# A change to a kernel

A Trainium2 kernel in raw Bass. Each change is traced through the code before it is run; then its result is given, and at the end why.

## The inputs

From the reference program:

~~~python
kernel_name = 'mk_gnn_resnorm_d4_gnn_r16_9bc49c'
~~~

The reference program's inputs, by name, type and shape:

~~~text
x: float32 [3125, 128]
src: int32 [50000]
dst: int32 [50000]
edge_attr_128: float32 [50000, 128]
edge_weight: float32 [50000]
L0_gnn_W1: float32 [128, 128]
L0_gnn_b1: float32 [128]
L0_gnn_W2: float32 [128, 128]
L0_gnn_b2: float32 [128]
L0_gnn_W3: float32 [128, 128]
L0_gnn_b3: float32 [128]
L1_gnn_weight_l: float32 [128, 128]
L1_gnn_weight_r: float32 [128, 128]
L1_gnn_att: float32 [1, 4, 32]
L1_gnn_bias: float32 [128]
L2_gnn_W_f: float32 [384, 128]
L2_gnn_b_f: float32 [128]
L2_gnn_W_s: float32 [384, 128]
L2_gnn_b_s: float32 [128]
L3_gnn_conv_W: float32 [10, 128, 128]
L3_gnn_conv_b: float32 [10, 128]
L3_gnn_ln_g: float32 [10, 128]
L3_gnn_ln_b: float32 [10, 128]
L3_gnn_res_W: float32 [128, 128]
L3_gnn_res_b: float32 [128]
L3_gnn_res_g: float32 [128]
L3_gnn_res_beta: float32 [128]
~~~

## The kernel

This version passes the check below. Parts that the changes do not touch are left out, as marked.

~~~python
import numpy as np
import concourse.bass as bass
from concourse import mybir
F32 = mybir.dt.float32
I32 = mybir.dt.int32
BF16 = mybir.dt.bfloat16
F32R = mybir.dt.float32r
ALU = mybir.AluOpType
ACT = mybir.ActivationFunctionType
AX = mybir.AxisListType
N = 3125
E = 50000
D = 128
T = 125
# ... lines 15 to 17 left out
EB = 512
PARTS = 3
# ... lines 20 to 34 left out
class Semaphores:
    def __init__(self, nc):
        self.nc, self.taken, self.c, self.stages = nc, [], {}, 0
    def take(self, name):
        self.taken.append(self.nc.alloc_semaphore(name))
        return self.taken[-1]
# ... lines 41 to 88 left out
def edge_lanes(nc, c, d, x_src, x_dst, x_w, x, columns):
    from contextlib import ExitStack
    with ExitStack() as ctx:
# ... lines 92 to 96 left out
        before = c["h_t"][0:ER, 2 * EC:3 * EC].bitcast(I32)
        step = c["h_t"][0:ER, 3 * EC:4 * EC + 1]
        ramp_i = c["h_t"][:, 2400:3040].bitcast(I32)
        spare = columns[:, 1, :, :].rearrange("p s c -> p (s c)")
# ... lines 101 to 132 left out
        earlier = c["dinv_b"][:, 2560:2688]
# ... lines 134 to 150 left out
         s_lt, s_tab, s_p, s_lx, s_xt, s_xc, s_q, s_k) = (c["sems"].take("lanes_" + n) for n in names)
        s_gl = [c["sems"].take(f"lanes_gathered_{k}") for k in range(GC)]
        s_fix = c["sems"].take("lanes_made_local")
# ... lines 154 to 361 left out
         s_af, s_ao, s_t6, s_mb, s_mk, s_d, s_v, s_in, s_rt, s_n, s_t, s_c, s_po, s_of) = (c["sems"].take("build_" + n) for n in names)
# ... lines 363 to 599 left out
        "sems": Semaphores(nc),
# ... lines 601 to 603 left out
        "pair_src": sb("pair_src", [128, KP], I32), "pair_dst": sb("pair_dst_local", [128, KP]),
# ... lines 605 to 614 left out
HEADS, HF = 4, 32
# ... lines 616 to 627 left out
PQ = 4
FILLERS = 6
KP = NU + NS - 1
KP += -KP % 32
NPB = KP // PQ
# ... lines 633 to 635 left out
class EdgePath:
# ... lines 637 to 646 left out
        self.after = sb("pairs_up_to_tile", [NS - 1, 1])
# ... lines 648 to 663 left out
            c["sems"].take("path_" + n) for n in names)
# ... lines 665 to 750 left out
    def vector(self, dve, n):
        c, ps, vec, breaks = self.c, self.ps, self.nc.vector, self.breaks
# ... lines 753 to 775 left out
        if n == 6:
# ... lines 777 to 779 left out
            vec.tensor_copy(c["pair_src"][:, :], ps[:, 0, 0:KP]).then_inc(self.s_dl, 1)
# ... lines 781 to 806 left out
class Layers:
    def __init__(self, nc, c, ctx, tag, weights, vectors, norm, ring=None):
        sb, _ = scope(nc, ctx)
# ... lines 810 to 814 left out
        self.rows = sb(tag + "_vector_rows", [self.nv * L, D])
# ... lines 816 to 821 left out
    def take_weights(self):
        self.s_w = self.c["sems"].take(self.tag + "_weights_loaded")
    def take(self):
        self.s_a = [self.c["sems"].take(f"{self.tag}_adjacency_loaded_{k}") for k in range(2)]
    def make_ring(self, nc, ctx):
        sb, _ = scope(nc, ctx)
        self.ring = sb(self.tag + "_adjacency", [128, 2, NS, BW])
        self.take()
        self.s_first = [self.c["sems"].take(f"{self.tag}_first_adjacency_loaded_{k}") for k in range(FIRST_PARTS)]
# ... lines 831 to 833 left out
    def load_layer(self, eng, l):
        eng.dma_start(self.w[:, l, :], self.weights[l]).then_inc(self.s_w, 16)
        for r, v in enumerate(self.vectors):
            eng.dma_start(self.rows[r * self.L + l:r * self.L + l + 1, :], v[l].unsqueeze(0)).then_inc(self.s_w, 16)
# ... lines 838 to 840 left out
    def begin_ring(self, eng, d):
        for k, sem in enumerate(self.s_first):
# ... lines 843 to 851 left out
class NormTail:
    def __init__(self, nc, c, ctx, tag, other, work):
        sb, _ = scope(nc, ctx)
# ... lines 855 to 858 left out
        (self.s_t, self.s_c, self.s_sq, self.s_vr, self.s_ln, self.s_dv, self.s_o, self.s_e) = (c["sems"].take(f"{tag}_{n}") for n in (
# ... lines 860 to 872 left out
    def scalar(self, act, j):
# ... lines 874 to 882 left out
        self.nc.scalar.activation(sq, self.variance[:, 0:n], ACT.Ln, bias=self.eps[:, 0:1]).then_inc(self.s_ln, 1)
        act.wait_ge(self.s_ln, j + 1)
        self.nc.scalar.activation(sq, sq, ACT.Exp, scale=-0.5).then_inc(self.s_dv, 1)
# ... lines 886 to 892 left out
class NormHead:
    def __init__(self, nc, c, tag):
        self.nc, self.c = nc, c
        (self.s_t, self.s_c, self.s_sq, self.s_vr, self.s_ln, self.s_dv, self.s_o) = (c["sems"].take(f"{tag}_{n}") for n in (
# ... lines 897 to 905 left out
    def tensor_variance(self, pe, j):
        n = SPANS[j][1]
        pe.wait_ge(self.s_sq, j + 1)
        if j >= 2:
            pe.wait_ge(self.s_ln, j - 1)
# ... lines 911 to 917 left out
    def scalar_deviation(self, act, j):
        sq = self.sq[j % 2][:, 0:SPANS[j][1]]
        act.wait_ge(self.s_vr, j + 1)
        self.nc.scalar.activation(sq, self.variance[j % 2][:, 0:SPANS[j][1]], ACT.Ln, bias=self.eps[:, 0:1]).then_inc(self.s_ln, 1)
        act.wait_ge(self.s_ln, j + 1)
        self.nc.scalar.activation(sq, sq, ACT.Exp, scale=-0.5).then_inc(self.s_dv, 1)
# ... lines 924 to 932 left out
class NodesNorm:
    def __init__(self, nc, c, ctx, other, out):
        sb, _ = scope(nc, ctx)
        self.nc, self.c, self.other, self.out = nc, c, other, out
        self.t = sb("norm_work", [128, 2, BW])
        self.rows = sb("out_nodes", [T, 2, WIDE, D])
# ... lines 939 to 941 left out
        self.scale = sb("out_deviation", [T, 2, WIDE])
        (self.s_t, self.s_tt, self.s_m, self.s_c, self.s_sq, self.s_v, self.s_ln, self.s_dv, self.s_o) = (c["sems"].take(f"out_{n}") for n in (
            "sum_ready", "tiles_turned", "features_summed", "tiles_centred", "squares_ready", "squares_summed", "log_ready", "deviation_ready", "tiles_scaled"))
        self.s_st = [c["sems"].take(f"out_stored_{k}") for k in range(2)]
# ... lines 946 to 959 left out
    def scalar(self, act, j):
        rows, _, k = self.tiles(j)
# ... lines 962 to 964 left out
        self.nc.scalar.activation(self.sq[:, 0:k, :], rows, ACT.Square).then_inc(self.s_sq, 1)
# ... lines 966 to 968 left out
        self.nc.scalar.activation(self.scale[:, j % 2, 0:k], self.spread[:, j % 2, 0:k], ACT.Ln, bias=self.eps[0:T, 0:1], scale=1.0 / D).then_inc(self.s_ln, 1)
        act.wait_ge(self.s_ln, j + 1)
        self.nc.scalar.activation(self.scale[:, j % 2, 0:k], self.scale[:, j % 2, 0:k], ACT.Exp, scale=-0.5).then_inc(self.s_dv, 1)
# ... lines 972 to 974 left out
    def vector(self, dve, j):
        rows, turned, k = self.tiles(j)
        vec = self.nc.vector
# ... lines 978 to 982 left out
        vec.scalar_tensor_tensor(rows, self.total[:, j % 2, 0:k].unsqueeze(2).to_broadcast([T, k, D]), -1.0 / D, turned, ALU.mult, ALU.add).then_inc(self.s_c, 1)
        dve.wait_ge(self.s_sq, j + 1)
        if j >= 2:
            dve.wait_ge(self.s_ln, j - 1)
        vec.tensor_reduce(self.spread[:, j % 2, 0:k], self.sq[:, 0:k, :], AX.X, ALU.add).then_inc(self.s_v, 1)
        dve.wait_ge(self.s_dv, j + 1)
        vec.tensor_tensor(rows, rows, self.scale[:, j % 2, 0:k].unsqueeze(2).to_broadcast([T, k, D]), ALU.mult).then_inc(self.s_o, 1)
    def store(self, sp, j):
        s0, k = READY[j][0], len(READY[j])
        sp.wait_ge(self.s_o, j + 1)
        for r in SPREAD:
            sp.dma_start(self.out[s0 * T:(s0 + k) * T, :].rearrange("(s r) f -> r s f", r=T)[r, :, :], self.rows[r, j % 2, 0:k, :]).then_inc(self.s_st[j % 2], 16)
# ... lines 995 to 997 left out
class TablesTail:
    def __init__(self, nc, c, d, ctx, norm, weights, rows, room, path):
        sb, _ = scope(nc, ctx)
        self.nc, self.c, self.norm, self.weights, self.rows, self.table = nc, c, norm, weights, rows, d["h_r"]
# ... lines 1002 to 1005 left out
        self.s_w, self.s_m, self.s_p, self.s_r, self.s_c = (c["sems"].take("gat_" + n) for n in (
            "weights_loaded", "tiles_multiplied", "parts_ready", "rest_ready", "sources_copied"))
        self.s_st = [c["sems"].take(f"gat_sources_stored_{k}") for k in range(2)]
# ... lines 1009 to 1023 left out
    def scalar(self, act, j):
        s0, n = READY[j][0], len(READY[j])
        act.wait_ge(self.s_m, 2 * j + 1)
        self.nc.scalar.copy(self.rows[:, 0, s0:s0 + n, :], self.target[:, 0:n, :]).then_inc(self.s_p, 1)
        for p in (1, 2):
            act.wait_ge(self.s_r, 2 * j + p)
            self.nc.scalar.copy(self.rows[:, p, s0:s0 + n, :], self.rest[:, 0:n, :]).then_inc(self.s_p, 1)
    def vector(self, dve, j):
# ... lines 1032 to 1037 left out
        self.nc.vector.tensor_tensor(self.rest[:, 0:n, :], self.target[:, 0:n, :], self.rows[:, 0, s0:s0 + n, :], ALU.subtract).then_inc(self.s_r, 1)
        dve.wait_ge(self.s_p, 3 * j + 2)
        self.nc.vector.tensor_tensor(self.rest[:, 0:n, :], self.rest[:, 0:n, :], self.rows[:, 1, s0:s0 + n, :], ALU.subtract).then_inc(self.s_r, 1)
# ... lines 1041 to 1048 left out
class Residual:
    FROM, EVERY = 8, 3
    def __init__(self, nc, c, ctx, l):
# ... lines 1052 to 1057 left out
        (self.s_y, self.s_sq, self.s_vr, self.s_ln, self.s_dv, self.s_nm, self.s_o, self.s_x) = (c["sems"].take("identity_" + n) for n in (
# ... lines 1059 to 1078 left out
    def scalar_squares(self, act, n):
        k = self.at(n + 1)
        if k is not None:
# ... lines 1082 to 1085 left out
            self.nc.scalar.activation(self.sq[:, 0:cols], self.ps[:, 0:cols], ACT.Square, bias=self.row[0]).then_inc(self.s_sq, 1)
    def scalar_deviation(self, act, n):
        k = self.at(n)
        if k is not None:
            sq = self.sq[:, 0:SPANS[k][1]]
            act.wait_ge(self.s_vr, k + 1)
            self.nc.scalar.activation(sq, self.variance[:, 0:SPANS[k][1]], ACT.Ln, bias=self.eps[:, 0:1]).then_inc(self.s_ln, 1)
            act.wait_ge(self.s_ln, k + 1)
            self.nc.scalar.activation(sq, sq, ACT.Exp, scale=-0.5).then_inc(self.s_dv, 1)
    def scalar_gelu(self, act, n):
        k = self.at(n)
        if k is not None:
            c0, cols = SPANS[k]
            act.wait_ge(self.s_nm, k + 1)
            self.nc.scalar.activation(self.sum[:, c0:c0 + cols], self.normed[:, 0:cols], ACT.Gelu, bias=self.row[2], scale=self.row[1]).then_inc(self.s_o, 1)
# ... lines 1101 to 1112 left out
def gcn_layers(nc, c, d, ly, tail, path=None, branch=None, nodes=None, tables=None, head=None):
# ... lines 1114 to 1116 left out
    with ExitStack() as ctx:
# ... lines 1118 to 1137 left out
        (s_hm, s_hs, s_bs, s_br, s_cs, s_vt, s_bm, s_vec, s_sq, s_vr, s_dv, s_nm, s_ln, s_out, s_e) = (
            c["sems"].take(f"{tag}_{n}") for n in names)
        s_mr, s_lo = c["sems"].take(f"{tag}_mean_weights_ready"), c["sems"].take(f"{tag}_squares_split")
# ... lines 1141 to 1177 left out
        def _(pe):
# ... lines 1179 to 1183 left out
            nc.tensor.transpose(vp[:, 0:nv * L], ly.rows[:, :], c["ident"][0:nv * L, 0:nv * L]).then_inc(s_vt, 1)
# ... lines 1185 to 1263 left out
        def _(act):
# ... lines 1265 to 1277 left out
            for n, (l, b, c0, cols) in enumerate(blocks):
                row = [vecs[:, r * L + l:r * L + l + 1] for r in range(nv)]
                yk = y[:, n % Y, 0:cols]
                if not norm:
                    act.wait_ge(s_br, n + 1)
                    nc.scalar.activation(c["h_t"][:, c0:c0 + cols], yk, ACT.Relu, bias=row[0]).then_inc(s_out, 1)
# ... lines 1284 to 1291 left out
                nc.scalar.activation(sq[:, 0:cols], yk, ACT.Square, bias=row[0]).then_inc(s_sq, 1)
# ... lines 1293 to 1297 left out
                nc.scalar.activation(sq[:, 0:cols], mp[:, 1, 0:cols], ACT.Ln, bias=eps[:, 0:1]).then_inc(s_ln, 1)
                act.wait_ge(s_ln, n + 1)
                nc.scalar.activation(sq[:, 0:cols], sq[:, 0:cols], ACT.Exp, scale=-0.5).then_inc(s_dv, 1)
                act.wait_ge(s_nm, n + 1)
                nc.scalar.activation(c["h_t"][:, c0:c0 + cols], yb[:, 0:cols], ACT.Gelu, bias=row[2], scale=row[1]).then_inc(s_out, 1)
# ... lines 1303 to 1307 left out
        def _(dve):
# ... lines 1309 to 1328 left out
            def scale(l, b):
# ... lines 1330 to 1393 left out
HOLD = BEHIND + 6
def attention(nc, c, d, att, rows, acc, meanwhile):
    from contextlib import ExitStack
    with ExitStack() as ctx:
        sb, pb = scope(nc, ctx)
        HW = HF + 1
# ... lines 1400 to 1408 left out
        xj = sb("source_rows", [128, HOLD, PQ, D])
# ... lines 1410 to 1412 left out
        oh = sb("att_node_onehot", [128, 4, PQ, T])
# ... lines 1414 to 1430 left out
        scale = sb("carried_scale", [T, HEADS])
        msg = sb("messages", [128, 2, PQ, HEADS, HW])
        p_z = pb("score_terms_psum", [128, 2, 512])
# ... lines 1434 to 1436 left out
        p_a = pb("pair_sum_psum", [128, 2, 512])
# ... lines 1438 to 1442 left out
        (s_in, s_ps, s_at, s_fs, s_fr, s_cl, s_oht, s_far, s_oh, s_z, s_lo, s_u, s_s, s_sc, s_T, s_up, s_lt, s_r, s_rc, s_rn, s_bd,
         s_fl, s_dp, s_c, s_cc, s_hf, s_tp, s_d, s_k, s_kk, s_sl, s_x, s_w, s_wc, s_msg, s_A, s_rs, s_O, s_hv) = (c["sems"].take("att_" + n) for n in names)
        s_g = [c["sems"].take(f"att_sources_gathered_{k}") for k in range(HOLD)]
        s_dr = [c["sems"].take(f"att_node_rows_loaded_{k}") for k in range(4)]
        s_bk = [c["sems"].take(f"att_breaks_loaded_{k}") for k in range(3)]
# ... lines 1448 to 1455 left out
        def _(pool):
            for b in range(NPB):
                if b >= HOLD:
                    pool.wait_ge(s_msg, b - HOLD + 1)
                for q in range(PQ):
                    pool.indirect_dma_start(xj[:, b % HOLD, q, :], None, d["h_r"],
                                            bass.IndirectOffsetOnAxis(ap=c["pair_src"][:, b * PQ + q:b * PQ + q + 1], axis=0)).then_inc(s_g[b % HOLD], 16)
            for b in range(NPB - HOLD, NPB):
                pool.wait_ge(s_g[b % HOLD], 16 * PQ * (b // HOLD + 1))
            for s0, n in GROUPS:
                pool.wait_ge(s_O, min(NU + s0 + n, KP))
# ... lines 1467 to 1491 left out
        def _(pe):
            def terms(b):
                tile = four(nc, pe, c["pair_tile"], b, NS - 1)
                pe.wait_ge(s_oht, b + 1)
                pe.wait_ge(s_g[b % HOLD], 16 * PQ * (b // HOLD + 1))
                if b >= 2:
                    pe.wait_ge(s_u, b - 1)
                for q in range(PQ):
                    o = p_z[:, b % 2, q * 128:(q + 1) * 128]
                    nc.tensor.matmul(o, xj[:, b % HOLD, q, :], c["ident"][:, :], start=True, stop=False, is_transpose=True)
                    for p in range(PARTS):
                        m = nc.tensor.matmul(o, rows[:, p, bass.ds(tile[q], 1), :].rearrange("r o f -> r (o f)"), oht[:, b % 2, q * 128:(q + 1) * 128],
                                             start=False, stop=p == PARTS - 1)
                m.then_inc(s_z, 1)
# ... lines 1506 to 1528 left out
            def weights(s):
# ... lines 1530 to 1533 left out
                if s >= 1:
                    pe.wait_ge(s_wc, PER_SB * s)
                    pe.wait_ge(s_msg, PER_SB * s)
                nc.tensor.transpose(p_w[:, 0:NL], wt[:, :], c["ident"][0:NL, 0:NL]).then_inc(s_w, 1)
            def keep_busy(b):
                s = b // PER_SB
                if s >= 2:
                    pe.wait_ge(s_sc, s - 1)
                for _ in range(FILLERS):
                    nc.tensor.matmul(p_s[:, s % 2, 128:512], rows[:, 0, 0, :], rows[:, 0, 0:3, :].rearrange("r s f -> r (s f)"), start=True, stop=True)
            def scatter(b):
                pe.wait_ge(s_msg, b + 1)
                pe.wait_ge(s_oh, b + 1)
                if b >= LATE:
                    pe.wait_ge(s_O, PQ * (b - 1))
                elif b >= 1:
                    pe.wait_ge(s_O, PQ * b)
                for q in range(PQ):
                    m = nc.tensor.matmul(sums(b)[0:T, q // 2, (q % 2) * SW:(q % 2 + 1) * SW], oh[:, b % 4, q, :],
                                         msg[:, b % 2, q, :, :].rearrange("p h f -> p (h f)"), start=True, stop=True)
                m.then_inc(s_A, 1)
# ... lines 1555 to 1557 left out
            for i in range(NPB + BEHIND + 1):
# ... lines 1559 to 1566 left out
                if 1 <= i < NPB:
                    keep_busy(i - 1)
                if 1 <= i <= NPB:
# ... lines 1570 to 1572 left out
                if i < NPB:
                    terms(i)
        @block.scalar
        def _(act):
            nc.scalar.preload_act_table_set(LOG_EXP)
            def copy_weights(b):
                act.wait_ge(s_w, b // PER_SB + 1)
                if b >= 1:
                    act.wait_ge(s_msg, b)
                if b >= 2:
                    act.wait_ge(s_A, b - 1)
                r = b % PER_SB * PQ
                nc.scalar.copy(msg[:, b % 2, :, :, HF:HW].rearrange("p q h o -> p q (h o)"), p_w[:, 0:NL].rearrange("p (h j) -> p j h", h=HEADS)[:, r:r + PQ, :]
                               ).then_inc(s_wc, 1)
            def onehots(b):
                if b >= 1:
                    act.wait_ge(s_oh, b)
                for q in range(PQ):
                    k = b * PQ + q
                    i = nc.scalar.activation(far[:, q, :], c["ramp"][:, 0:T], ACT.Abs, bias=c["pair_dst"][:, k:k + 1], scale=-1.0)
                i.then_inc(s_far, 1)
                act.wait_ge(s_far, b + 1)
                if b >= 4:
                    act.wait_ge(s_A, b - 3)
                nc.scalar.activation(oh[:, b % 4, :, :], far[:, :, :], ACT.Relu, bias=1.0, scale=-1.0).then_inc(s_oh, 1)
            def sloped(b):
                act.wait_ge(s_z, b + 1)
                if b >= 2:
                    act.wait_ge(s_u, b - 1)
                nc.scalar.activation(low[:, b % 2, :], p_z[:, b % 2, :], ACT.Copy, scale=SLOPE).then_inc(s_lo, 1)
# ... lines 1603 to 1614 left out
            def share(s):
# ... lines 1616 to 1618 left out
                nc.scalar.activation(keep[:, :], drop[:, :], ACT.Exp).then_inc(s_k, 1)
            def exponents(s):
# ... lines 1621 to 1623 left out
                nc.scalar.activation(wt[:, :], df[:, :], ACT.Exp).then_inc(s_x, 1)
            nc.scalar.activation(acc[:, :, :, :].rearrange("r w s f -> r (w s f)"), c["ramp"][0:T, 0:1].to_broadcast([T, 2 * NS * SW]), ACT.Copy, scale=0.0
                                 ).then_inc(s_cl, 1)
            act.wait_ge(s_ps, 1)
            for i in range(NPB + BEHIND):
# ... lines 1629 to 1634 left out
                if 1 <= i <= NPB:
# ... lines 1636 to 1638 left out
                if 0 <= i - BEHIND + AHEAD < NPB:
# ... lines 1640 to 1642 left out
            nc.scalar.activation(c["h_t"][:, :], c["ramp"][:, 0:1].to_broadcast([128, N]), ACT.Copy, scale=0.0)
        @block.vector
        def _(dve):
# ... lines 1646 to 1659 left out
            def onehots_t(b):
                dve.wait_ge(s_dr[b % 4], 16 * (b // 4 + 1))
                if b >= 2:
                    dve.wait_ge(s_z, b - 1)
                vec.tensor_scalar(oht[:, b % 2, :], dr[0:T, b % 4, :], c["lane"][0:T, 0:1], None, ALU.is_equal).then_inc(s_oht, 1)
            def leaky(b):
# ... lines 1666 to 1668 left out
                vec.tensor_tensor(u[:, b % 3, :], low[:, b % 2, :], p_z[:, b % 2, :], ALU.max).then_inc(s_u, 1)
# ... lines 1670 to 1707 left out
            def carried(s):
# ... lines 1709 to 1711 left out
                vec.scalar_tensor_tensor(scale[:, :], p_k, first[:, s:s + 1], others[:, s:s + 1].to_broadcast([T, HEADS]), ALU.mult, ALU.add).then_inc(s_sl, 1)
            def message(b):
                dve.wait_ge(s_wc, b + 1)
                r = b % PER_SB * PQ
                spread = p_w[:, 0:NL].rearrange("p (h j) -> p j h", h=HEADS)[:, r:r + PQ, :]
                vec.tensor_tensor(msg[:, b % 2, :, :, 0:HF], xj[:, b % HOLD, :, :].rearrange("p q (h f) -> p q h f", h=HEADS),
                                  spread.unsqueeze(3).to_broadcast([128, PQ, HEADS, HF]), ALU.mult).then_inc(s_msg, 1)
            def merge(b):
                tile = four(nc, dve, c["pair_tile"], b, NS - 1)
                s = b // PER_SB
                dve.wait_ge(s_A, b + 1)
                carries = b % PER_SB == 0 and b
                if carries:
                    dve.wait_ge(s_sl, s + 1)
                    dve.wait_ge(s_O, PQ * b)
                    for w in range(2):
                        heads = acc[:, w, bass.ds(tile[0], 1), :].rearrange("r o (h f) -> r (o h) f", h=HEADS)
                        vec.tensor_tensor(heads, heads, scale[:, :].unsqueeze(2).to_broadcast([T, HEADS, HW]), ALU.mult).then_inc(s_rs, 1)
                for q in range(PQ):
                    k = b * PQ + q
                    dve.wait_ge(s_O, k - 1) if k >= 2 else dve.wait_ge(s_cl, 1)
                    if carries and q < 2:
                        dve.wait_ge(s_rs, 2 * s)
                    o = acc[:, q % 2, bass.ds(tile[q], 1), :].rearrange("r o f -> r (o f)")
                    vec.tensor_tensor(o, o, sums(b)[0:T, q // 2, (q % 2) * SW:(q % 2 + 1) * SW], ALU.add).then_inc(s_O, 1)
            onehots_t(0)
            for i in range(NPB + BEHIND + 1):
                if BEHIND <= i < NPB + BEHIND:
                    message(i - BEHIND)
                if 1 <= i <= NPB:
# ... lines 1742 to 1744 left out
                if i + 1 < NPB:
# ... lines 1746 to 1750 left out
                if i > BEHIND:
                    merge(i - BEHIND - 1)
                if at(i, 2) is not None:
                    maxima(at(i, 2))
class Bridge:
    def __init__(self, nc, c, ctx):
        sb, _ = scope(nc, ctx)
        self.w = sb("gate_node_weights", [128, 2, 2 * D])
        self.bias = sb("gate_bias", [T, 2 * D])
        self.att_bias = sb("attention_bias", [128, 1])
        self.s_w, self.s_n = (c["sems"].take("bridge_" + n) for n in ("weights_loaded", "weights_negated"))
    def load(self, eng, nc, w_f, w_s, b_f, b_s, att_bias):
# ... lines 1763 to 1765 left out
        eng.dma_start(self.bias[:, 0:D], b_f.unsqueeze(0).to_broadcast([T, D])).then_inc(self.s_w, 16)
        eng.dma_start(self.bias[:, D:2 * D], b_s.unsqueeze(0).to_broadcast([T, D])).then_inc(self.s_w, 16)
# ... lines 1768 to 1770 left out
GROUPS = [(s, min(4, NS - s)) for s in range(0, NS, 4)]
def bridge_and_gate(nc, c, d, br, acc, rows, ea, w_f, w_s, ly, room):
    from contextlib import ExitStack
    with ExitStack() as ctx:
        sb, pb = scope(nc, ctx)
        HW, W, NG_ = HF + 1, 2 * D, len(GROUPS)
        near, wide = room
        out = near[0:T, 0:2 * 4 * W].rearrange("r (k s f) -> r k s f", k=2, s=4)
        y = near[0:T, 8 * W:8 * W + 8 * D].rearrange("r (k s f) -> r k s f", k=2, s=4)
        t = near[:, 8 * W + 8 * D:8 * W + 8 * D + 2 * CW].rearrange("f (k c) -> f k c", k=2)
        we = sb("edge_weights", [128, W])
        xj = near[:, 0:4 * PQ * W].rearrange("p (k q f) -> p k q f", k=4, q=PQ)
# ... lines 1783 to 1785 left out
        oh = sb("gate_node_onehot", [128, 4, PQ, T])
        oht = sb("gate_node_onehot_t", [T, 2, PQ * 128], BF16)
        z = wide[:, N:N + 2 * PQ * W].rearrange("p (k q f) -> p k q f", k=2, q=PQ)
        ab = sb("gate_core_abs", [128, PQ, W])
        sp_ = sb("gate_core_softplus", [128, PQ, W])
        msg = sb("gate_messages", [128, 2, PQ, D])
        odd = wide[:, 0:N]
        den = sb("weight_sum", [T, 2, 4, HEADS])
        inv = sb("weight_sum_inverse", [T, 2, 4, HEADS])
        sq = sb("norm1_squares", [128, 2, CW])
        eps = sb("norm1_eps", [128, 1])
        full = sb("gate_target_full", [T, 3, 4, W])
        banks = pb("gate_banks", [128, 8, 512])
        CORES = 3
        p_t = banks[:, 0, :].rearrange("f (k r) -> f k r", k=4)
        p_v = banks[:, 1, :]
        p_c = banks[:, 2:4, :]
        p_src = [banks[0:T, k:k + 2, :].rearrange("r a (b f) -> r (a b) f", b=2) for k in (4, 6)]
        p_tgt = [p_src[1], p_src[0]]
        stage = [out[:, 0, :, :], out[:, 1, :, :], ab[0:T, :, :], sp_[0:T, :, :]]
        p_e, p_a = banks[:, 0, :], banks[:, 1, :]
        places = banks[:, 1, PQ * T:PQ * T + 3 * PQ]
        p_z = banks[:, 2:8, :].rearrange("p (k a) c -> p k a c", k=CORES)
        def core_of(b):
            return p_z[:, b % CORES, :, :].rearrange("p a (b f) -> p (a b) f", b=2)
        def gate_of(b):
            return p_z[:, b % CORES, 0, :].rearrange("p (q f) -> p q f", q=PQ)
        names = ("eps_ready", "sums_guarded", "sums_inverse", "tiles_normed", "tiles_turned", "sum_ready", "centred", "squares_ready", "variance_ready",
                 "log_ready", "deviation_ready", "out", "targets_multiplied", "sources_multiplied", "sources_biased", "first_part", "rest", "second_part",
                 "third_part")
        (s_e, s_sg, s_si, s_y, s_tt, s_t, s_c, s_sq, s_vr, s_l1, s_dv, s_o, s_mt, s_ms, s_sc, s_p0, s_r, s_p1, s_p2) = (
            c["sems"].take("bridge_" + n) for n in names)
        s_st = [c["sems"].take(f"bridge_sources_stored_{k}") for k in range(4)]
        names = ("weights_loaded", "weights_negated", "sums_cleared", "onehot", "onehot_t", "edge_t", "edge_t_copied",
                 "core_sum", "core_sum_read", "core_abs", "core_exp", "log", "softplus", "gate", "messages", "pair_sums", "node_sums", "columns_summed",
                 "places_copied", "first_columns_summed")
        (s_w, s_wn, s_cl, s_oh, s_oht, s_eT, s_et, s_z, s_zr, s_ab, s_ex, s_ln, s_sp, s_gt, s_msg, s_A, s_O, s_fin, s_pl, s_fp) = (
# ... lines 1823 to 1832 stand in the diff
            for r in SPREAD:
                queue.dma_start(d["p_src"][s0 * T:(s0 + n) * T, :].rearrange("(s r) f -> r s f", r=T)[r, :, :], stage[g % 4][r, 0:n, :]).then_inc(s_st[g % 4], 16)
        @block.gpsimd
        def _(pool):
            pool.wait_ge(s_y, NG_)
            nc.gpsimd.memset(odd[:, :], 0.0).then_inc(s_cl, 1)
            for k in range(4):
                pool.wait_ge(s_st[k], 32 * len(range(k, NG_, 4)))
            for b in range(NPB):
                if b >= 4:
# ... lines 1843 to 1851 stand in the diff
                nc.gpsimd.tensor_tensor(c["h_t"][:, c0:c0 + n], c["h_t"][:, c0:c0 + n], odd[:, c0:c0 + n], ALU.add).then_inc(s_fp, 1)
            pool.wait_ge(s_fp, NSP - 1)
        @block.sync
        def _(sp):
            def edges(b):
# ... lines 1857 to 1864 left out
                for q in range(PQ):
                    sp.dma_start(e_n[:, k, q, :], ea[bass.ds(first[q], 128), :]).then_inc(s_ed[k], 16)
            sp.dma_start(we[:, 0:D], w_f[2 * D:3 * D, :]).then_inc(s_w, 16)
            sp.dma_start(we[:, D:W], w_s[2 * D:3 * D, :]).then_inc(s_w, 16)
# ... lines 1869 to 1872 left out
            for b in range(4, NPB):
# ... lines 1874 to 1877 left out
            for b in range(NPB - 4, NPB):
# ... lines 1879 to 1881 left out
        def _(pe):
# ... lines 1883 to 1920 left out
            def transposes(b):
# ... lines 1922 to 1924 left out
                for q in range(PQ):
                    m = nc.tensor.transpose(p_e[:, q * 128:(q + 1) * 128], e_n[:, b % 4, q, :], c["ident"][:, :])
                m.then_inc(s_eT, 1)
            def core(b):
# ... lines 1929 to 1935 left out
                if b >= CORES:
                    pe.wait_ge(s_msg, b - CORES + 1)
                for q in range(PQ):
                    o = p_z[:, b % CORES, q // 2, (q % 2) * W:(q % 2 + 1) * W]
                    nc.tensor.matmul(o, e_t[:, b % 2, q * 128:(q + 1) * 128], we[:, :], start=True, stop=False)
                    for p in range(PARTS):
                        m = nc.tensor.matmul(o, oht[:, b % 2, q * 128:(q + 1) * 128], rows[:, p, bass.ds(tile[q], 1), :].rearrange("r o f -> r (o f)"),
                                             start=False, stop=p == PARTS - 1)
                m.then_inc(s_z, 1)
            def keep_busy(n):
                pe.wait_ge(s_et, NPB)
# ... lines 1947 to 1958 stand in the diff
                    center(i)
                if there(i + 1):
                    turn(i + 1)
                if i == 2:
# ... lines 1963 to 1972 left out
            core(0)
            for b in range(NPB):
                if b + 2 < NPB:
                    transposes(b + 2)
                if b + 1 < NPB:
                    core(b + 1)
                else:
                    keep_busy(16)
                if b >= 1:
                    scatter(b - 1)
            keep_busy(8)
            scatter(NPB - 1)
            keep_busy(6)
        @block.scalar
        def _(act):
            nc.scalar.preload_act_table_set(LOG_EXP)
            def squares(g):
                cols = GROUPS[g][1] * T
                act.wait_ge(s_c, g + 1)
                if g >= 2:
                    act.wait_ge(s_o, g - 1)
                nc.scalar.activation(sq[:, g % 2, 0:cols], p_c[:, g % 2, 0:cols], ACT.Square).then_inc(s_sq, 1)
            def deviation(g):
                cols = GROUPS[g][1] * T
                act.wait_ge(s_vr, g + 1)
                nc.scalar.activation(sq[:, g % 2, 0:cols], p_v[:, 0:cols], ACT.Ln, bias=eps[:, 0:1]).then_inc(s_l1, 1)
                act.wait_ge(s_l1, g + 1)
                nc.scalar.activation(sq[:, g % 2, 0:cols], sq[:, g % 2, 0:cols], ACT.Exp, scale=-0.5).then_inc(s_dv, 1)
            def first_part(g):
                s0, n = GROUPS[g]
                act.wait_ge(s_mt, g + 1)
                nc.scalar.copy(rows[:, 0, s0:s0 + n, :], p_tgt[g % 2][:, 0:n, :]).then_inc(s_p0, 1)
            def second_part(g):
                s0, n = GROUPS[g]
                act.wait_ge(s_r, g + 1)
                nc.scalar.copy(rows[:, 1, s0:s0 + n, :], full[:, g % 3, 0:n, :]).then_inc(s_p1, 1)
            def copy_edges(b):
                act.wait_ge(s_eT, b + 1)
                if b >= 2:
# ... lines 2012 to 2019 stand in the diff
                    squares(i)
                if there(i - 3) and (i - 3) % 2:
                    store(act, i - 3)
                if there(i):
                    deviation(i)
            for g in range(NG_ + 1):
                if there(g):
                    first_part(g)
                if there(g - 1):
                    second_part(g - 1)
# ... lines 2030 to 2048 stand in the diff
            vec.memset(eps[:, :], EPS).then_inc(s_e, 1)
            def normed(g):
                s0, n = GROUPS[g]
                a = acc[:, 0, s0:s0 + n, :].rearrange("r s (h f) -> r s h f", h=HEADS)
# ... lines 2053 to 2071 left out
            def biased(g):
# ... lines 2073 to 2076 left out
                vec.tensor_tensor(stage[g % 4][:, 0:n, :], p_src[g % 2][:, 0:n, :], br.bias[:, :].unsqueeze(1).to_broadcast([T, n, W]), ALU.add).then_inc(s_sc, 1)
            def rest(g):
# ... lines 2079 to 2082 left out
                vec.tensor_tensor(full[:, g % 3, 0:n, :], p_tgt[g % 2][:, 0:n, :], rows[:, 0, s0:s0 + n, :], ALU.subtract).then_inc(s_r, 1)
            def third_part(g):
                s0, n = GROUPS[g]
                dve.wait_ge(s_p1, g + 1)
                vec.tensor_tensor(rows[:, 2, s0:s0 + n, :], full[:, g % 3, 0:n, :], rows[:, 1, s0:s0 + n, :], ALU.subtract).then_inc(s_p2, 1)
            def copy_places(b):
                n = min(3, NPB - b) * PQ
                if b:
                    dve.wait_ge(s_oh, b)
                vec.tensor_copy(places[:, 0:n], c["pair_dst"][:, b * PQ:b * PQ + n]).then_inc(s_pl, 1)
            def onehots(b):
                dve.wait_ge(s_dr[b % 4], 16 * (b // 4 + 1))
                if b >= 2:
                    dve.wait_ge(s_z, b - 1)
                vec.tensor_scalar(oht[:, b % 2, :], dr[0:T, b % 4, :], c["lane"][0:T, 0:1], None, ALU.is_equal).then_inc(s_oht, 1)
                if b >= 4:
                    dve.wait_ge(s_A, b - 3)
                dve.wait_ge(s_pl, b // 3 + 1)
# ... lines 2101 to 2127 stand in the diff
                    vec.tensor_tensor(o, o, p_a[:, q * T:(q + 1) * T], ALU.add).then_inc(s_O, 1)
            def fold_last():
                c0, n = SPANS[NSP - 1]
                dve.wait_ge(s_O, PQ * (DONE[NSP - 1] + 1))
                vec.tensor_tensor(c["h_t"][:, c0:c0 + n], c["h_t"][:, c0:c0 + n], odd[:, c0:c0 + n], ALU.add).then_inc(s_fin, 1)
                dve.wait_ge(s_fin, 1)
            normed(0)
            normed(1)
            for i in range(NG_ + 3):
# ... lines 2137 to 2140 left out
                if i == 0:
                    dve.wait_ge(br.s_w, br.LOADS)
                    vec.tensor_scalar(br.w[:, :, 0:D], br.w[:, :, 0:D], -1.0, None, ALU.mult).then_inc(br.s_n, 1)
                    vec.tensor_scalar(br.bias[:, 0:D], br.bias[:, 0:D], -1.0, None, ALU.mult).then_inc(br.s_n, 1)
# ... lines 2145 to 2156 left out
                    onehots(i - 7)
            for g in range(NG_ + 1):
                if there(g):
                    rest(g)
                if there(g - 1):
# ... lines 2162 to 2168 stand in the diff
                if b % 3 == 1 and b + 2 < NPB:
                    copy_places(b + 2)
                if b + 2 < NPB:
                    onehots(b + 2)
                if b >= 1:
# ... lines 2174 to 2183 stand in the diff
    c = shared_tensors(nc)
    c["sems"].begin(c)
    d = dram_scratch(nc)
    c["adj_stored"] = [c["sems"].take(f"adjacency_columns_stored_{k}") for k in range(2)]
    c["dinv_loaded"], c["dinv_stored"] = c["sems"].take("dinv_loaded"), c["sems"].take("dinv_stored")
# ... lines 2189 to 2193 left out
    near = middle.enter_context(nc.sbuf_tensor("near_room", [128, PARTS * NS * D // 2], F32))
    rows = near[0:T, :].bitcast(BF16).rearrange("r (p s f) -> r p s f", p=PARTS, s=NS)
    with ExitStack() as held:
        sb, _ = scope(nc, held)
# ... lines 2198 to 2215 left out
        gcn_layers(nc, c, d, ly, norm, path=path, tables=TablesTail(nc, c, d, held, norm, (a["L1_gnn_weight_l"], a["L1_gnn_weight_r"]), rows, near, path))
    c["sems"].end()
    wf, ws = a["L2_gnn_W_f"], a["L2_gnn_W_s"]
    with middle:
        sb, _ = scope(nc, middle)
# ... lines 2221 to 2223 left out
        attention(nc, c, d, a["L1_gnn_att"], rows, acc,
# ... lines 2225 to 2228 left out
    c["sems"].end()
# ... lines 2230 to 2236 left out
def kernel(**inputs):
# ... lines 2238 to 2243 left out
    for name in _INS:
        a = _np.ascontiguousarray(inputs[name])
        if name == 'edge_attr_128':
            rows = _np.zeros((E + EB, D), a.dtype)
            rows[:E] = a
            a = rows
# ... lines 2250 to 2255 left out
~~~

## The check

Each version is built for the chip and then run in the instruction-level simulator with its race detector on. The run must end, and the outputs must be finite and agree with the reference within bounds. A version can fail by a data race, a semaphore race, a deadlock, NaN or inf, wrong values, a read of memory that it has not written, or a refusal by the build. The simulator fills memory that was never written with NaN and refuses most reads of bytes that still belong to an earlier tile.

## Change 1, to the kernel above

~~~diff
--- before.py
+++ after.py
@@ -1823,10 +1823,14 @@
             c["sems"].take("gate_" + n) for n in names)
         s_g = [c["sems"].take(f"gate_sources_gathered_{k}") for k in range(4)]
         s_ed = [c["sems"].take(f"gate_edges_loaded_{k}") for k in range(4)]
+        s_gf = c["sems"].take("gate_first_half_gathered")
         s_dr = [c["sems"].take(f"gate_node_rows_loaded_{k}") for k in range(4)]
         block = ctx.enter_context(nc.Block(no_gpsimd_drain=True))
         def there(g):
             return 0 <= g < NG_
+        ENDING = NPB - 1
+        def parts(b):
+            return ((0, PQ // 2), (PQ // 2, PQ)) if b == ENDING else ((0, PQ),)
         def store(queue, g):
             s0, n = GROUPS[g]
             queue.wait_ge(s_sc, g + 1)
@@ -1843,9 +1847,11 @@
                     pool.wait_ge(s_zr, b - 3)
                 for q in range(PQ):
                     pool.indirect_dma_start(xj[:, b % 4, q, :], None, d["p_src"],
-                                            bass.IndirectOffsetOnAxis(ap=c["pair_src"][:, b * PQ + q:b * PQ + q + 1], axis=0)).then_inc(s_g[b % 4], 16)
-            for b in range(NPB - 4, NPB):
+                                            bass.IndirectOffsetOnAxis(ap=c["pair_src"][:, b * PQ + q:b * PQ + q + 1], axis=0)).then_inc(s_gf if b == ENDING and q < PQ // 2 else s_g[b % 4], 16)
+            for b in range(NPB - 4, ENDING):
                 pool.wait_ge(s_g[b % 4], 16 * PQ * (b // 4 + 1))
+            pool.wait_ge(s_gf, 16 * PQ // 2)
+            pool.wait_ge(s_g[ENDING % 4], 16 * (PQ * (ENDING // 4) + PQ // 2))
             for j in range(NSP - 1):
                 c0, n = SPANS[j]
                 pool.wait_ge(s_O, PQ * (DONE[j] + 1))
@@ -1947,12 +1953,13 @@
                 for _ in range(n):
                     nc.tensor.matmul(p_e[:, :], rows[:, 0, 0, 0:128], rows[:, 0, 1:3, :].rearrange("r s f -> r (s f)"), start=True, stop=True)
             def scatter(b):
-                pe.wait_ge(s_msg, b + 1)
-                if b >= 1:
-                    pe.wait_ge(s_O, PQ * b)
-                for q in range(PQ):
-                    m = nc.tensor.matmul(p_a[:, q * T:(q + 1) * T], msg[:, b % 2, q, :], oh[:, b % 4, q, :], start=True, stop=True)
-                m.then_inc(s_A, 1)
+                for k, (q0, q1) in enumerate(parts(b)):
+                    pe.wait_ge(s_msg, b + k + 1)
+                    if b >= 1 and k == 0:
+                        pe.wait_ge(s_O, PQ * b)
+                    for q in range(q0, q1):
+                        m = nc.tensor.matmul(p_a[:, q * T:(q + 1) * T], msg[:, b % 2, q, :], oh[:, b % 4, q, :], start=True, stop=True)
+                    m.then_inc(s_A, 1)
             turn(0)
             for i in range(NG_ + 2):
                 if there(i):
@@ -2012,8 +2019,9 @@
                     act.wait_ge(s_z, b - 1)
                 nc.scalar.copy(e_t[:, b % 2, :], p_e[:, :]).then_inc(s_et, 1)
             def gate(b):
-                act.wait_ge(s_sp, b + 1)
-                nc.scalar.activation(gate_of(b), sp_[:, :, 0:D], ACT.Exp, scale=-1.0).then_inc(s_gt, 1)
+                for k, (q0, q1) in enumerate(parts(b)):
+                    act.wait_ge(s_sp, b + k + 1)
+                    nc.scalar.activation(gate_of(b)[:, q0:q1, :], sp_[:, q0:q1, 0:D], ACT.Exp, scale=-1.0).then_inc(s_gt, 1)
             act.wait_ge(s_e, 1)
             for i in range(NG_ + 3):
                 if there(i):
@@ -2030,19 +2038,20 @@
                 if g in (3, 4):
                     copy_edges(g - 3)
             for b in range(NPB):
-                act.wait_ge(s_zr, b + 1)
-                if b >= 1:
-                    act.wait_ge(s_ln, b)
-                nc.scalar.activation(ab[:, :, :], z[:, b % 2, :, :], ACT.Abs).then_inc(s_ab, 1)
-                if b + 2 < NPB:
-                    copy_edges(b + 2)
-                if b >= 1:
-                    gate(b - 1)
-                act.wait_ge(s_ab, b + 1)
-                nc.scalar.activation(ab[:, :, :], ab[:, :, :], ACT.Exp, scale=-1.0).then_inc(s_ex, 1)
-                act.wait_ge(s_ex, b + 1)
-                nc.scalar.activation(core_of(b), ab[:, :, :], ACT.Ln, bias=1.0).then_inc(s_ln, 1)
-            gate(NPB - 1)
+                for k, (q0, q1) in enumerate(parts(b)):
+                    act.wait_ge(s_zr, b + k + 1)
+                    if b >= 1 and k == 0:
+                        act.wait_ge(s_ln, b)
+                    nc.scalar.activation(ab[:, q0:q1, :], z[:, b % 2, q0:q1, :], ACT.Abs).then_inc(s_ab, 1)
+                    if b + 2 < NPB:
+                        copy_edges(b + 2)
+                    if b >= 1 and b + k != ENDING:
+                        gate(ENDING - 1 if k else b - 1)
+                    act.wait_ge(s_ab, b + k + 1)
+                    nc.scalar.activation(ab[:, q0:q1, :], ab[:, q0:q1, :], ACT.Exp, scale=-1.0).then_inc(s_ex, 1)
+                    act.wait_ge(s_ex, b + k + 1)
+                    nc.scalar.activation(core_of(b)[:, q0:q1, :], ab[:, q0:q1, :], ACT.Ln, bias=1.0).then_inc(s_ln, 1)
+            gate(ENDING)
         @block.vector
         def _(dve):
             vec = nc.vector
@@ -2101,27 +2110,39 @@
                 place = places[:, b % 3 * PQ:(b % 3 + 1) * PQ]
                 vec.tensor_tensor(oh[:, b % 4, :, :], c["ramp"][:, 0:T].unsqueeze(1).to_broadcast([128, PQ, T]),
                                   place.unsqueeze(2).to_broadcast([128, PQ, T]), ALU.is_equal).then_inc(s_oh, 1)
-            def add(b):
-                dve.wait_ge(s_z, b + 1)
-                dve.wait_ge(s_g[b % 4], 16 * PQ * (b // 4 + 1))
-                if b >= 2:
+            def add(b, k=0):
+                q0, q1 = parts(b)[k]
+                if k == 0:
+                    dve.wait_ge(s_z, b + 1)
+                if b < ENDING:
+                    dve.wait_ge(s_g[b % 4], 16 * PQ * (b // 4 + 1))
+                elif k == 0:
+                    dve.wait_ge(s_gf, 16 * PQ // 2)
+                else:
+                    dve.wait_ge(s_g[b % 4], 16 * (PQ * (b // 4) + PQ // 2))
+                if b >= 2 and k == 0:
                     dve.wait_ge(s_sp, b - 1)
-                vec.tensor_tensor(z[:, b % 2, :, :], core_of(b), xj[:, b % 4, :, :], ALU.add).then_inc(s_zr, 1)
-            def softplus(b):
-                dve.wait_ge(s_ln, b + 1)
-                if b >= 1:
+                vec.tensor_tensor(z[:, b % 2, q0:q1, :], core_of(b)[:, q0:q1, :], xj[:, b % 4, q0:q1, :], ALU.add).then_inc(s_zr, 1)
+            def softplus(b, k=0):
+                q0, q1 = parts(b)[k]
+                dve.wait_ge(s_ln, b + k + 1)
+                if b >= 1 and k == 0:
                     dve.wait_ge(s_msg, b)
-                vec.scalar_tensor_tensor(sp_[:, :, :], z[:, b % 2, :, :], 0.0, core_of(b), ALU.max, ALU.add).then_inc(s_sp, 1)
-            def message(b):
-                dve.wait_ge(s_gt, b + 1)
-                dve.wait_ge(s_oh, b + 1)
-                if b >= 2:
-                    dve.wait_ge(s_A, b - 1)
-                vec.tensor_tensor(msg[:, b % 2, :, :], gate_of(b), sp_[:, :, D:W], ALU.mult).then_inc(s_msg, 1)
+                vec.scalar_tensor_tensor(sp_[:, q0:q1, :], z[:, b % 2, q0:q1, :], 0.0, core_of(b)[:, q0:q1, :], ALU.max, ALU.add).then_inc(s_sp, 1)
+            def message(b, k=0):
+                q0, q1 = parts(b)[k]
+                dve.wait_ge(s_gt, b + k + 1)
+                if k == 0:
+                    dve.wait_ge(s_oh, b + 1)
+                    if b >= 2:
+                        dve.wait_ge(s_A, b - 1)
+                vec.tensor_tensor(msg[:, b % 2, q0:q1, :], gate_of(b)[:, q0:q1, :], sp_[:, q0:q1, D:W], ALU.mult).then_inc(s_msg, 1)
             def merge(b):
                 node = four(nc, dve, c["pair_node"], b, N - T)
-                dve.wait_ge(s_A, b + 1)
+                starts = {q0: k for k, (q0, _) in enumerate(parts(b))}
                 for q in range(PQ):
+                    if q in starts:
+                        dve.wait_ge(s_A, b + starts[q] + 1)
                     k = b * PQ + q
                     dve.wait_ge(s_O, k - 1) if k >= 2 else dve.wait_ge(s_cl, 1)
                     o = (odd if q % 2 else c["h_t"])[:, bass.ds(node[q], T)]
@@ -2162,7 +2183,7 @@
                     third_part(g - 1)
             add(0)
             for b in range(NPB):
-                if b >= 1:
+                if 1 <= b < ENDING:
                     softplus(b - 1)
                 if b >= 2:
                     merge(b - 2)
@@ -2174,10 +2195,15 @@
                     message(b - 1)
                 if b + 1 < NPB:
                     add(b + 1)
-            softplus(NPB - 1)
-            merge(NPB - 2)
-            message(NPB - 1)
-            merge(NPB - 1)
+                if b + 1 == ENDING:
+                    softplus(b)
+                    add(ENDING, 1)
+            softplus(ENDING, 0)
+            softplus(ENDING, 1)
+            merge(ENDING - 1)
+            message(ENDING, 0)
+            message(ENDING, 1)
+            merge(ENDING)
             fold_last()
 def graph_network(nc, a, out):
     from contextlib import ExitStack
~~~

### Trace

1. The hunks in order.
- Adds semaphore `s_gf`, `ENDING = NPB - 1` and `parts(b)`, which is ((0,2),(2,4)) for the last block and ((0,4),) otherwise.
- Pool: for the last block the gathers of q 0 and 1 increment `s_gf`, and those of q 2 and 3 increment `s_g[ENDING % 4]`. The closing waits follow.
- PE `scatter`: the last block has two halves writing `p_a`, with `s_msg` waits and `s_A` increments per half.
- ACT `gate`: two halves on `sp_` and `gate_of(b)`, with `s_sp` waits and `s_gt` increments.
- ACT loop: halves of `ab`, `z` and `core_of(b)`, with `s_zr`, `s_ab`, `s_ex` and `s_ln`.
- DVE `add`, `softplus`, `message`, `merge`: the same halves, and `merge` waits `s_A` at q 0 and q 2.
- DVE loop and tail: the order changes for the last two blocks.

2. Gathers. Write E for `ENDING`. Do the sums match the waits? Two DMAs of 16 go to `s_gf`, giving 32, and `add(E, 0)` waits for `16 * PQ // 2` = 32. Slot E%4 receives 64 per earlier use and 32 on the last, and the wait is `16 * (PQ * (ENDING // 4) + PQ // 2)`. Both are full totals, as the Trainium skill's DMA page requires when completions share a semaphore. Could the last two gathers satisfy the wait of block E-4? Pool issues block E only after `pool.wait_ge(s_zr, b - 3)`, which comes after `add(E-4)`. This also protects `xj`. Closed.

3. DVE order near the end. Trip b=E-1 gives softplus(E-2), merge(E-3), message(E-2), add(E,0), softplus(E-1), add(E,1). Trip b=E skips softplus and gives merge(E-2), message(E-1). The tail is softplus(E,0), softplus(E,1), merge(E-1), message(E,0), message(E,1), merge(E).
ACT trip E-1 gives Abs, gate(E-2), Exp, Ln (`s_ln` = E). ACT trip E, k=0 gives Abs, Exp, Ln (E+1) without a gate, because `b + k != ENDING` is false. Then k=1 gives Abs, gate(E-1), Exp, Ln (E+2). After that comes gate(E).

4. Is there a cycle? softplus(E-1) needs `s_ln` E from ACT trip E-1. That trip needs `s_zr` E, from add(E-1), and for gate(E-2) `s_sp` E-1. Both come earlier. add(E,1) then gives `s_zr` E+2, so ACT k=1 proceeds. gate(E-1) needs `s_sp` E, posted by softplus(E-1). message(E-1) needs `s_gt` E from that gate. softplus(E,0) needs `s_ln` E+1 and `s_msg` E. scatter(E) needs `s_O` 4E, from merge(E-1), which precedes message(E,0). No cycle appears.

5. SBUF reuse. z[E%2] was last read by softplus(E-2), covered by `s_sp` E-1 in `add(E, 0)`. The second half follows on the same engine with that wait already passed. `ab` halves are disjoint, and the last reader of the old contents is Ln(E-1), covered by `s_ln` E. `sp_` is overwritten after `s_msg` E. gate(E-1) also reads it, but message(E-1) waited for `s_gt` E. `msg[E%2]` is covered by `s_A` E-1. Closed.

6. PSUM layout. `p_z` has three pairs of banks. `core_of(b)` puts q 0 and 1 (256 columns each) in bank a=0, and q 2 and 3 in bank a=1. When ACT writes Ln of half 1 into bank a=1, DVE may read half 0 in softplus(E,0) from bank a=0. Those banks differ. add(E,1) reads bank a=1 while Ln half 0 writes a=0, which also differs. ACT Ln half 1 cannot start before add(E,1) is done, by `s_zr` E+2. Closed for the core.

7. `gate_of(b)` is `p_z[:, b % CORES, 0, :]` split into four runs of 128, so all four q share bank a=0. Half 0 is columns 0:256 and half 1 is columns 256:512. Does gate half 0 overwrite a core value still needed? It needs `s_sp` E+1, after softplus(E,0) read columns 0:512. softplus(E,1) reads the other bank. The values are safe.

8. Does anything keep gate(E) half 1 apart from message(E,0)? ACT half 1 waits `act.wait_ge(s_sp, b + k + 1)` = E+2, posted by softplus(E,1), which DVE issues before merge(E-1) and message(E,0). DVE message(E,0) waits `s_gt` E+1, posted by gate half 0, plus `s_oh` and `s_A` E-1. Neither waits for the other. After gate half 0, ACT goes straight to an Exp writing columns 256:512 of bank a=0. At that time DVE may read columns 0:256 of the same bank on all 128 partitions. The bytes differ, but the Trainium skill's PSUM page says two engines on one bank and quadrant at once raise `PSUM_COLLISION`, disjoint columns included. Before the change, `message` waited for the only gate increment, which excluded this pair.

9. Might merge(E-1) delay message(E,0) past half 1? It takes some time: four adds of [128,125]. That is timing and not a wait. The ordering stays absent, whatever a particular run shows.

10. `p_a` is `banks[:, 1, :]`, one bank for all four q (500 columns). scatter(E) half 0 posts `s_A` E+1. Half 1 waits only `s_msg` E+2 and then writes columns 250:500. `merge(E)` follows message(E,1) on DVE, waits `s_A` E+1 at q=0, and reads columns 0:125. The wait for E+2 comes only at q=2. So the release of PE half 1 is the completion of message(E,1), just when DVE turns to merge q=0. The overlap of PE write and DVE read in bank 1 is very likely here. Formerly `merge` waited once for all four matmuls. This is a second unordered bank pair.

11. Is there an ordering through `s_O`? scatter(E) waits `s_O` 4E at k=0 only, and merge q=0 needs `s_O` 4E-1. Neither orders half 1 against the reads of q 0 and 1. The fillers `keep_busy` write `p_e`, bank 0, and do not touch it.

12. Remaining counts. `s_O` still rises once per q, so `fold_last` and Pool's `DONE` waits hold. Operands are slices of the former ones in the same memory, with the same dtypes, so no new legality question arises. The semaphore total cannot be formed, because takes are left out, and one name is added.

13. Weighing. Gathers, SBUF slots, counts and progress all close, and the values would be right by bytes. Two pairs share a PSUM bank with no ordering: gate(E) half 1 against message(E,0), and scatter(E) half 1 against merge(E) q 0 and 1. The first is met earlier, and the second is the tighter in time. The forecast is a PSUM bank conflict reported by the race detector. The remaining doubt is whether disjoint columns are reported.

Verdict before the run: it fails with a data race (chance of passing: 14 in 100).

### Result

The version failed with a data race.

~~~text
PsumBankConflict: PSUM bank conflict (core 0): DVE READ(gate_banks) and the earlier Activation WRITE(gate_banks) both use PSUM bank 4, partitions 0-31, and nothing orders them: the earlier instruction is Activation instruction #1958 and engine DVE is only synchronized with Activation instructions through #1957.
Prior Instruction I-46948 : ACT Activation wait:S[gate_softplus]>=105 out=[dt.float32@gate_banks_set+2304:[[4096, 128], [1, 256]]] in=[dt.float32@gate_core_softplus_set+512:[[1024, 128], [256, 2], [1, 128]], 0, -1, 0] func=ActivationFunctionType.Exp  update:S[gate_gate]++1
Current Instruction I-52411 : DVE TensorTensor wait:S[gate_pair_sums]>=102 out=[dt.float32@gate_messages_set+512:[[1024, 128], [1, 256]]] in=[dt.float32@gate_banks_set+2048:[[4096, 128], [1, 256]], dt.float32@gate_core_softplus_set+128:[[1024, 128], [256, 2], [1, 128]]] op=AluOpType.mult  update:S[gate_messages]++1
~~~

## Trying a fix

Step 8 found it: #1958 is gate(103) half 1, writing columns 256:512 of bank 4 after `gate_softplus` 105. message(103, 0) reads columns 0:256, covered only through #1957. Separate banks preserve the split. Step 10 names the sibling in `p_a`: merge must await both scatter halves.

~~~diff
--- before.py
+++ after.py
@@ -1810,5 +1810,5 @@
             return p_z[:, b % CORES, :, :].rearrange("p a (b f) -> p (a b) f", b=2)
         def gate_of(b):
-            return p_z[:, b % CORES, 0, :].rearrange("p (q f) -> p q f", q=PQ)
+            return core_of(b)[:, :, 0:D]
         names = ("eps_ready", "sums_guarded", "sums_inverse", "tiles_normed", "tiles_turned", "sum_ready", "centred", "squares_ready", "variance_ready",
                  "log_ready", "deviation_ready", "out", "targets_multiplied", "sources_multiplied", "sources_biased", "first_part", "rest", "second_part",
@@ -2140,8 +2140,6 @@
             def merge(b):
                 node = four(nc, dve, c["pair_node"], b, N - T)
-                starts = {q0: k for k, (q0, _) in enumerate(parts(b))}
+                dve.wait_ge(s_A, b + len(parts(b)))
                 for q in range(PQ):
-                    if q in starts:
-                        dve.wait_ge(s_A, b + starts[q] + 1)
                     k = b * PQ + q
                     dve.wait_ge(s_O, k - 1) if k >= 2 else dve.wait_ge(s_cl, 1)
~~~

Gate half 1 now writes bank 5 after softplus(103, 1) has read it, while message(103, 0) reads bank 4. Whole blocks use both core banks, already guarded by `s_sp` and `s_msg`. merge(103) waits for `s_A` 105, which needs only the earlier message(103, 1), so no cycle arises. No count or space is added. The remaining risk is a further conflict hidden by the first, or one in left-out lines. Chance of passing: 88 in 100.

The patched version passed the check.

The run confirms that both edits together pass; the patched version was not run on a chip. The bank move cures the gate pair but changes `gate_of` for all blocks. The `merge` edit cures the `p_a` pair, gives up overlapping q 0 and 1 with scatter half 1, and is not proven alone. "merge must await both scatter halves" is too strong: another bank for half 1 would also do. "Needs only the earlier message(103, 1)" leaves out a wait: scatter(103) half 0, which precedes half 1 on PE, also waits for `s_O` 412 from merge(102). DVE issues that merge earlier too, so there is still no cycle.

## Why change 1 failed

The deciding rule, from the message and the Trainium skill's PSUM page, counts accesses by bank and quadrant, not by bytes: two engines need an order between them even on disjoint columns. Before the change, one gate increment covered the whole bank before `message` read it, and one `s_A` increment covered all four matmuls before `merge` did. A chip would be harmed if the two overlap: the page reports `PSUM_COLLISION`, with colliding reads mostly wrong.

The trace in hindsight. Steps 7 and 8 decided it: the four q share bank a=0, and neither wait orders gate half 1 against `message(E, 0)`.

The result settles the doubt in step 13: disjoint columns are reported. Step 10's pair, scatter half 1 against `merge` q 0 and 1, was never reported by a run; the patched version removes it together with the first. Step 13's "the tighter in time" was a guess, not run. Step 12 left the semaphore total open because of left-out lines; the patched version neither adds nor drops a name.

To carry over. When one instruction on a PSUM tile is split into halves with their own semaphore counts, check for each half whether it shares a bank and quadrant with the other, and whether one engine may read or write one half while another engine reads or writes the other.
